# A change to a kernel

A Trainium2 kernel in raw Bass. Each change is traced through the code before it is run; then its result is given, and at the end why.

## The inputs

From the reference program:

~~~python
kernel_name = 'mk_conv_attn_hybrid_d2_conv_nchw768_r4_b6fe8a'
~~~

The reference program's inputs, by name, type and shape:

~~~text
x: float32 [4, 192, 16, 16]
L0_conv_w1: float32 [2, 8, 24, 24]
L0_conv_b1: float32 [2, 8, 24]
L0_conv_w2: float32 [2, 8, 24, 24]
L0_conv_b2: float32 [2, 8, 24]
L1_attn_w_qkv: float32 [192, 576]
L1_attn_b_qkv: float32 [576]
L1_attn_w_proj: float32 [192, 192]
L1_attn_b_proj: float32 [192]
L1_ffn_w_gate: float32 [192, 16]
L1_ffn_expert_bias: float32 [16]
L1_ffn_wg: float32 [16, 192, 384]
L1_ffn_wu: float32 [16, 192, 384]
L1_ffn_wd: float32 [16, 384, 192]
L1_ffn_swg: float32 [192, 384]
L1_ffn_swu: float32 [192, 384]
L1_ffn_swd: float32 [384, 192]
~~~

## The kernel

This version passes the check below. Parts that the changes do not touch are left out, as marked.

~~~python
from contextlib import ExitStack
import numpy as np
import concourse.bass as bass
from concourse import mybir
F32 = mybir.dt.float32
BF16 = mybir.dt.bfloat16
F16 = mybir.dt.float16
F32R = mybir.dt.float32r
I32 = mybir.dt.int32
U32 = mybir.dt.uint32
ALU = mybir.AluOpType
ACT = mybir.ActivationFunctionType
AX = mybir.AxisListType
B, C, H, W = 4, 192, 16, 16
N = H * W
TOK = B * N
NT = TOK // 128
CH = C // 2
WF = W // 2 + 1
MODES = H * WF
MA = 80
MB = MODES - MA
BLK = 24
GC = 2 * BLK
GROUPS = C // GC
IM = 64
LAMBDA = 0.01
HEADS, HD = 12, 16
QUAD = 4
QUADS = HEADS // QUAD
UNITS = 2 * QUADS
LEAD = 3
SPAN = B * UNITS
SCALE = HD ** -0.5
E, TOPK, FF = 16, 2, 384
FC = FF // 128
TILE = 128
HALF = TILE // 2
HALVES_MAX = (TOK * TOPK + E * (HALF - 1)) // HALF
TILES = (HALVES_MAX + 1) // 2 // 2 * 2 + 1
SURE = TOK * TOPK // TILE
PAIRS = (TILES - 1) // 2
assert 2 * TILES >= HALVES_MAX and 2 * TILES <= 64
assert SURE % 2 == 0 and TILES % 2 == 1
SGU = 3 * FF
GU = 2 * FF + FF
DN = FC * C
MAIN = 37856
LATE = 3
BEFORE = 3
SPECTRAL = 2 * 2 * 768 + 3 * N + 4 * C + 3 * B * C + GROUPS * 2 * GC + 2 * GROUPS * B * MODES + B * (2 * C + IM - GC) + GROUPS * 129 + 4 * MODES
assert BEFORE * GU <= E * GU - SPECTRAL
EPS = 1e-5
ROUND = 1.5 * 2 ** 23
GUESS = float(0x5f3759df)
REFINE = 3
HALVES = (range(0, NT // 2), range(NT // 2, NT))
LOGIT_PARTS = [range(2 * b, 2 * b + 2) for b in range(B)]
LAST = range(NT - 2, NT)
SHIFT_ROW = 1
WQ = 3 * 2 * C + 3 * C
DENSE_AT = (None, None, 1, 3, 7, 13)
VALUES_AT = (5, 11, 17)
OUT_AT = (9, 15, 19)
TOKENS_AT = (14, 20)
LOGITS_AT = (18, 21)
RING = (2, 3, 4)
GU_GROUPS = ((0, 3), (3, 5), (5, 8), (8, 11), (11, 13), (13, 16))
DN_GROUPS = ((0, 4), (4, 8), (8, 12), (12, 16))
LD_GU = 16 * 4 * len(GU_GROUPS)
LD_DN = 16 * len(DN_GROUPS)
FILL_SET = 2
def constants():
    h, w = np.meshgrid(np.arange(H), np.arange(W), indexing="ij")
    k1, k2 = np.meshgrid(np.arange(H), np.arange(WF), indexing="ij")
    turn = (np.outer(h.ravel(), k1.ravel()) % H) / H + (np.outer(w.ravel(), k2.ravel()) % W) / W
    angle = 2 * np.pi * turn
    forward = np.concatenate([np.cos(angle), -np.sin(angle)], 1) / np.sqrt(N)
    twice = np.where((k2.ravel() == 0) | (k2.ravel() == W // 2), 1.0, 2.0)[:, None]
    real, imag = twice * np.cos(angle).T / np.sqrt(N), -twice * np.sin(angle).T / np.sqrt(N)
    order = np.arange(N).reshape(N // 4, 4).T.ravel()
    inverse = np.zeros((128, 3, N))
    inverse[:MA, 0], inverse[:MA, 2] = real[:MA, order], imag[:MA, order]
    inverse[:MB, 1], inverse[64:64 + MB, 1] = real[MA:, order], imag[MA:, order]
    p = np.arange(128)
    f = np.concatenate([
        forward.reshape(2, 128, 2 * MODES).transpose(1, 0, 2).reshape(128, -1),
        inverse.reshape(128, -1),
        np.eye(128),
        np.tile(np.arange(128), (128, 1)),
        TOPK * (p[:, None] + 128 * np.repeat(np.arange(NT), TOPK)[None, :]) + np.arange(NT * TOPK)[None, :] % TOPK + 1,
        np.tile(HALF * np.arange(64), (128, 1)),
        TOK * TOPK + 1 + p[:, None],
    ], 1).astype(np.float32)
    before = (p[:, None] < p[None, :]) * 1.0
    upto = (p[:, None] <= p[None, :]) * 1.0
    g = np.concatenate([before, np.ones((128, 128)), upto[:, :E]], 1)
    return f, g.astype(mybir.dt.np(BF16))
F_FWD = 0
F_INV = F_FWD + 2 * 2 * MODES
F_IDENT = F_INV + 3 * N
F_IOTA = F_IDENT + 128
F_PAIR = F_IOTA + 128
F_TILE0 = F_PAIR + NT * TOPK
F_SPARE = F_TILE0 + 64
F_ALL = F_SPARE + 1
def program(nc, a, out):
    ctx = ExitStack()
    with ctx:
        def sb(name, shape, dt=F32):
            return ctx.enter_context(nc.sbuf_tensor(name, shape, dt))
        def sem(name):
            return ctx.enter_context(nc.semaphore(name))
        xhat_rows = nc.dram_tensor("xhat_rows", [TOK, C], F32).ap()
        pair_rows = nc.dram_tensor("pair_rows", [TOK * TOPK + TILE, C], F32).ap()
# ... lines 116 to 118 left out
        ident = table(F_IDENT, F_IOTA)
# ... lines 120 to 123 left out
        before, ones, upto = cb[:, 0:128], cb[:, 128:256], cb[0:E, 256:256 + E]
# ... lines 125 to 131 left out
        tok = sb("tok", [128, NT, C])
        tok_b = sb("tok_b", [128, NT, C])
        main = sb("main", [128, MAIN])
        at = [0]
        def carve(cols, start=None):
            at[0] = (at[0] if start is None else start) + cols
            assert at[0] <= MAIN, at[0]
            return main[:, at[0] - cols:at[0]]
# ... lines 140 to 202 left out
        weight = carve(NT * TOPK).rearrange("p (t k) -> p t k", t=NT)
# ... lines 204 to 235 left out
        y_out = carve(2 * C).rearrange("p (s c) -> p s c", s=2)
        assert at[0] <= after_xT
        hidden = carve(2 * FF, temporary).rearrange("p (s f) -> p s f", s=2)
        w_gu = carve(2 * 2 * GU, E * GU).rearrange("p (s h f) -> p s h f", s=2, h=2)
        w_dn = carve(2 * 2 * DN).rearrange("p (s h f) -> p s h f", s=2, h=2)
        xgT = carve(2 * 2 * TILE).rearrange("p (s k n) -> p s k n", s=2, k=2)
        assert at[0] <= x_base
        y_back = carve(NT * TOPK * C, 0).rearrange("p (t k c) -> p t k c", t=NT, k=TOPK)
        out_T = carve(B * 2 * N).rearrange("p (b k n) -> p b k n", b=B, k=2)
        def read_back(queue, t):
            queue.dma_start(y_back[:, t].rearrange("p k c -> p (k c)"),
                            pair_rows[TOPK * TILE * t:TOPK * TILE * (t + 1), :].rearrange("(p k) c -> p (k c)", k=TOPK)).then_inc(back[t], 16)
        gu_e = lambda e: main[:, bass.ds(e * GU, GU)]
        dn_e = lambda e: down_all[:, bass.ds(e * DN, DN)]
        grid = ctx.enter_context(nc.psum_tensor("grid", [128, QUAD, 512], F32))
        bank = [grid[:, i, :] for i in range(QUAD)] + [ctx.enter_context(nc.psum_tensor(f"bank{i}", [128, 512], F32)) for i in range(QUAD, 8)]
        names = """ld_fwd ld_const ld_w1 ld_w2 ld_res ld_attn ld_qkv ld_shared ld_gu ld_dn
        zeroed w_zeroed w_spread filled eps_set negated
        spec_done spec_act spec_dve hid_done hid_ready y_done y_clipped y_ready img_done img_ready
        tok_done tok_ready tok_b_ready stats_ready mv_ready std_ready rstd_ready xhat_ready
        xT_done xT_ready v_bias_ready v_bias_done out_bias_ready first_done first_ready odd_rows_set dense_done dense_ready v_done v_ready smax_done smax_ready rT_done shift_ready
        st_done exp_ready pv_done by_query_ready recip_ready den_ready norm_ready proj_done attn_ready
        stats2 mv2 refined std2 rstd2 xhat2_ready xhat2_last xhat2_stored x2T_done x2T_ready
        logits_done gap_ready other_ready route member_ready tables_ready rank_done count_done base_done end_done inv_done
        padded_ready ended_ready is_part_ready id_tile_ready experts_done expert_ready used_ready loop_act loop_dve pair_ready slot_pair_ready scattered slot_token_ready
        sg_done su_done silu_s_ready hid_s_ready shared_done shared_ready
        xg_done xgT_ready w_gu_ready w_gu_first w_dn_ready gate_up_done silu_ready hidden_ready hT_done hT_ready down_done y_out_ready
        mixed half_mixed outT_done outT_ready stored""".split()
        S = {n: sem(n) for n in names}
        ld_pix = [sem(f"ld_pix{b}") for b in range(B)]
        gathered = [sem(f"gathered{p}") for p in range(2)]
        y_stored = [sem(f"y_stored{p}") for p in range(2)]
        back = [sem(f"back{i}") for i in range(NT)]
        spread_qk = [sem(f"spread_qk{i}") for i in range(2)]
        block = ctx.enter_context(nc.Block())
        def loop_pairs(engine, step):
            with engine.Fori(1, SURE // 2) as i:
                step(2 * i, 0, i)
                step(2 * i + 1, 1, i)
            step(SURE, 0, SURE // 2)
            used = engine.value_load(used_i[0:1, 0:1], min_val=SURE, max_val=TILES)
            with engine.Fori(SURE // 2, PAIRS - 1) as i:
                with engine.If(used > 2 * i + 1):
                    step(2 * i + 1, 1, i)
                    step(2 * i + 2, 0, i + 1)
            with engine.If(used > TILES - 2):
                for t in range(TILES - 2, TILES):
                    step(t, t % 2, t // 2)
        def shared_banks(u):
            return ((2, 3), (0, 1), (6, 7), (0, 2), (1, 3), (0, 2))[u]
        def shared_down_bank(u):
            return bank[(3, 1, 7, 6)[u]]
        def x2T_bank(b):
            return bank[7 if b < 2 else 5]
        def logit_bank(part):
            return (bank[5][:, 256:256 + NT * E], bank[4][:, 0:NT * E], bank[4][:, 0:NT * E],
                    bank[7][:, 0:NT * E])[part].rearrange("p (t e) -> p t e", t=NT)
        def attend_bank(quad):
            return bank[7 if quad == B * QUADS - 1 else 6]
        def out_bank(b):
            return bank[6 if b == B - 1 else 7]
        def max_bank(n, h):
            return bank[h if n == 0 else RING[(2 * n + h - 2) % 3]]
        def score_banks(n):
            i = 2 if n == SPAN - 2 else 0
            return slice(i, i + 2)
        def dense_quads(p):
            return [m for m in (2 * p + 1, 2 * p + 2) if m < B * QUADS]
        def dense_bank(p, form):
            if p == 0:
                return bank[(5, 6)[form]][:, 0:N]
            return bank[6][:, N:2 * N] if form else bank[7][:, 0:N]
        def wait_spread(engine, m):
            p = (m - 1) // 2
            copies = sum(len(dense_copies(c)) for c in range(p % 2, p + 1, 2))
            engine.wait_ge(spread_qk[p % 2], 16 * copies)
        def dense_copies(p):
            quads = dense_quads(p)
            slot = quads[0] % (2 * QUADS)
            together = [slice(0, 2)] if len(quads) == 2 and slot + 1 < 2 * QUADS else [slice(f, f + 1) for f in range(len(quads))]
            return [(forms, part) for forms in together for part in range(2)]
        def value_bank(b, h):
            if b == 0:
                return bank[RING[h]][:, 0:C]
            return bank[6][:, N:N + C] if h else bank[7][:, 0:C]
        def spectrum_units():
            for pair in range(2):
                for b in range(2 * pair, 2 * pair + 2):
                    yield bank[(3 * pair + b % 2) % 4][0:MA, 0:2 * C], y_low[0:MA, b].rearrange("p q r c -> p (q r c)")
                yield bank[(3 * pair + 2) % 4][:, 0:2 * C], y_high[:, 2 * pair:2 * pair + 2, :].rearrange("p b c -> p (b c)")
        def load_pixels(queue, b):
            queue.dma_start(pix[:, b, 0:2 * C].rearrange("p (k c) -> p k c", k=2),
                            a["x"][b].rearrange("c h w -> (c h w)").rearrange("(k p c) -> p k c", k=2, p=128)).then_inc(ld_pix[b], 16)
        def load_blocks(queue, dst, src, sem):
            for k in range(2):
                i, o = slice(BLK * k, BLK * k + BLK), slice(BLK * k, BLK * k + BLK)
                im = slice(IM + BLK * k, IM + BLK * k + BLK)
                block_k = src.rearrange("r (q k) i o -> k r i q o", k=2)[k]
                for r in range(2):
                    queue.dma_start(dst[i, :, r, o], block_k[r]).then_inc(sem, 16)
                    queue.dma_start(dst[im, :, 1 - r, o], block_k[r]).then_inc(sem, 16)
        @block.sync
        def _(sp):
# ... lines 339 to 377 left out
            sp.dma_start(shared_dn[:, :].rearrange("p (k c) -> p k c", k=FC),
                         a["swd"].rearrange("(k p) c -> p k c", k=FC)).then_inc(S["ld_shared"], 16)
            gu_all = main[:, 0:E * GU].rearrange("p (e g) -> p e g", g=GU)
            def load_gate_up(start, end):
                for cols, rows, src, source_rows in ((slice(0, FF), slice(0, 128), "wg", slice(0, 128)),
                                                     (slice(FF, 2 * FF), slice(0, 128), "wu", slice(C - 128, C)),
                                                     (slice(2 * FF, GU), slice(64, 128), "wg", slice(128, C)),
                                                     (slice(2 * FF, GU), slice(0, 64), "wu", slice(0, C - 128))):
                    sp.dma_start(gu_all[rows, start:end, cols],
                                 a[src][start:end, source_rows, :].rearrange("e p f -> p e f")).then_inc(S["ld_gu"], 16)
            def load_down(start, end):
                sp.dma_start(down_all[:, start * DN:end * DN].rearrange("p (x c) -> p x c", c=C),
                             a["wd"][start:end].rearrange("e f c -> (e f) c").rearrange("(x p) c -> p x c", p=128)).then_inc(S["ld_dn"], 16)
            def spread_rows(p):
                if p == 0:
                    sp.wait_ge(S["odd_rows_set"], 2)
                for forms, part in dense_copies(p):
                    last = dense_quads(p)[forms.stop - 1]
                    slot = last % (2 * QUADS) + 1
                    sp.wait_ge(S["dense_ready"], 2 * p + forms.stop)
                    if last >= 2 * QUADS:
                        sp.wait_ge(S["st_done"], 2 * (last - 2 * QUADS) + 2)
                    sp.dma_start(qk_sb[0:128:2, slot - (forms.stop - forms.start):slot, part, :],
                                 dense[64 * part:64 * part + 64, p % 2, forms, :]).then_inc(spread_qk[p % 2], 16)
# ... lines 402 to 410 left out
            load_gate_up(*GU_GROUPS[2])
            spread_rows(4)
            load_gate_up(*GU_GROUPS[3])
            load_down(*DN_GROUPS[2])
            spread_rows(5)
            load_gate_up(*GU_GROUPS[4])
            load_down(*DN_GROUPS[3])
            sp.wait_ge(S["st_done"], UNITS * B)
            load_gate_up(*GU_GROUPS[5])
            sp.wait_ge(S["scattered"], 1)
            for t in range(0, NT, 2):
                read_back(sp, t)
            for b in range(B):
                sp.wait_ge(S["outT_ready"], b + 1)
                sp.dma_start(out[b].rearrange("(k p) h w -> p k (h w)", k=2), out_T[0:CH, b]).then_inc(S["stored"], 16)
            sp.wait_ge(S["stored"], 16 * B)
        @block.gpsimd
        def _(pool):
            nc.gpsimd.memset(w1, 0.0).then_inc(S["zeroed"], 1)
            nc.gpsimd.memset(b1, 0.0).then_inc(S["zeroed"], 1)
            nc.gpsimd.memset(w2, 0.0).then_inc(S["zeroed"], 1)
            nc.gpsimd.memset(pix[:, :, 2 * C:], 0.0).then_inc(S["zeroed"], 1)
            pool.wait_ge(S["zeroed"], 4)
            nc.gpsimd.memset(b1[32:IM, :], 1.0).then_inc(S["zeroed"], 1)
            pool.wait_ge(S["zeroed"], 5)
            nc.gpsimd.memset(first_bias[:, 0:1], 0.0).then_inc(S["w_zeroed"], 1)
            nc.gpsimd.memset(first_bias[:, 1:2], 1.0).then_inc(S["w_zeroed"], 1)
            nc.gpsimd.memset(v_bias, 0.0).then_inc(S["w_zeroed"], 1)
# ... lines 439 to 449 left out
            nc.gpsimd.tensor_tensor(tok_b[:, :, :], tok[:, :, :],
                                    bproj_all[:, :].unsqueeze(1).broadcast_to([128, NT, C]), ALU.add).then_inc(S["tok_b_ready"], 1)
            pool.wait_ge(S["ld_const"], 2 * 16)
            nc.gpsimd.tensor_scalar(iota_h, iota, -1.0, None, ALU.mult).then_inc(S["tables_ready"], 1)
            nc.gpsimd.tensor_scalar(first_slot_h, iota[:, 0:32], float(TILE), None, ALU.mult).then_inc(S["tables_ready"], 1)
            nc.gpsimd.tensor_copy(pair_id_h, pair_id).then_inc(S["tables_ready"], 1)
            def store_rows(t):
                pool.dma_start(xhat_rows[128 * t:128 * t + 128, :], xhat2[:, t, :]).then_inc(S["xhat2_stored"], 16)
            refined = [0]
            def refine(instruction):
                refined[0] += 1
                instruction.then_inc(S["refined"], 1)
                pool.wait_ge(S["refined"], refined[0])
            for b in range(B - 1):
# ... lines 464 to 473 left out
                for t in range(2 * b, 2 * b + 2):
                    nc.gpsimd.tensor_scalar(xhat2[:, t, :], tok[:, t, :], meanvar[:, t, 0:1], rstd[:, t:t + 1],
                                            ALU.subtract, ALU.mult).then_inc(S["xhat2_ready"], 1)
                for t in range(2 * b, 2 * b + 2):
                    pool.wait_ge(S["xhat2_ready"], t + 1)
# ... lines 479 to 484 left out
            def gather(t):
                if t >= 2:
                    pool.wait_ge(S["xg_done"], t - 1)
                pool.indirect_dma_start(xg[:, t % 2, :], None, xhat_rows,
                                        bass.IndirectOffsetOnAxis(ap=slot_token[:, t:t + 1].bitcast(U32), axis=0)).then_inc(gathered[t % 2], 16)
            def scatter(t):
                pool.wait_ge(S["y_out_ready"], t + 1)
                if t:
                    pool.wait_ge(y_stored[(t - 1) % 2], 16 * ((t - 1) // 2 + 1))
                pool.indirect_dma_start(pair_rows, bass.IndirectOffsetOnAxis(ap=slot_pair[:, t:t + 1], axis=0),
                                        y_out[:, t % 2, :], None).then_inc(y_stored[t % 2], 16)
# ... lines 496 to 503 left out
            def last_pair(t):
                scatter(t)
                scatter(t + 1)
                pool.wait_ge(y_stored[(t + 1) % 2], 16 * ((t + 1) // 2 + 1))
# ... lines 508 to 523 left out
        def _(act):
# ... lines 525 to 543 left out
            def token_major(s):
                pair, h = s // 2, s % 2
                act.wait_ge(S["tok_done"], s + 1)
                dst = tok[:, 4 * pair + h:4 * pair + h + 3:2, :].rearrange("p b (g i) -> p b g i", i=3)
                src = bank[s][:, 0:3 * 128].rearrange("p (i b g) -> p b g i", i=3, b=2)
                act.activation(dst, src, ACT.Copy).then_inc(S["tok_ready"], 1)
            def deviations(tiles, mv, std_sem):
                act.wait_ge(S[mv], tiles.stop)
                act.activation(std[:, tiles.start:tiles.stop], meanvar[:, tiles.start:tiles.stop, 1], ACT.Sqrt, bias=eps_col).then_inc(S[std_sem], 1)
            def xT_rows(b):
                act.wait_ge(S["xT_done"], b + 1)
                act.activation(xT[:, b, :, :], bank[4 + b][:, :].rearrange("p (k n) -> p k n", k=2), ACT.Copy).then_inc(S["xT_ready"], 1)
            def first_queries_keys():
                act.wait_ge(S["ld_qkv"], 16 * 20)
                act.wait_ge(S["first_done"], 1)
                for part, src in enumerate((bank[4], bank[7])):
                    act.activation(qk_sb[:, 0, part], src[:, 0:N], ACT.Identity, bias=first_bias[:, part:part + 1]).then_inc(S["first_ready"], 1)
            def dense_rows(p):
                act.wait_ge(S["dense_done"], p + 1)
                if p >= 2:
                    wait_spread(act, dense_quads(p - 2)[0])
                for form, m in enumerate(dense_quads(p)):
                    j = m % QUADS
                    act.activation(dense[:, p % 2, form, :], dense_bank(p, form), ACT.Identity, bias=dense_bias[:, j:j + 1]).then_inc(S["dense_ready"], 1)
            def values(b):
                if b == 0:
                    act.wait_ge(S["filled"], FILL_SET)
                act.wait_ge(S["v_done"], b + 1)
                if b >= 2:
                    act.wait_ge(S["pv_done"], QUADS * (b - 1))
                for h in range(2):
                    act.activation(v_sb[:, b % 2, h, :, 0:HD], value_bank(b, h).rearrange("p (h d) -> p h d", d=HD), ACT.Copy).then_inc(S["v_ready"], 1)
            def tokens_for_experts(b):
                act.wait_ge(S["x2T_done"], b + 1)
                act.activation(x2T[:, b, :, :], x2T_bank(b)[:, :].rearrange("p (k n) -> p k n", k=2), ACT.Copy).then_inc(S["x2T_ready"], 1)
            def shared_silu(u):
                act.wait_ge(S["sg_done"], u + 1)
                if u >= 2:
                    act.wait_ge(S["hid_s_ready"], u - 1)
                act.activation(silu_s[u % 2], bank[shared_banks(u)[0]][:, :], ACT.Silu).then_inc(S["silu_s_ready"], 1)
            for s in range(2):
# ... lines 585 to 621 left out
            def columns(t, p):
                act.wait_ge(S["xg_done"], t + 1)
                if not (isinstance(t, int) and t < 2):
                    act.wait_ge(S["gate_up_done"], t - 1)
                act.activation(xgT[:, p], bank[5][:, 0:256].rearrange("p (k n) -> p k n", k=2), ACT.Copy).then_inc(S["xgT_ready"], 1)
            def expert(t, h):
                return act.value_load(expert_i[0:1, bass.ds(2 * t + h, 1)], min_val=0, max_val=E - 1)
            def down_weights(t, p):
                if not (isinstance(t, int) and t < 2):
                    act.wait_ge(S["down_done"], t - 1)
                for h in range(2):
                    act.activation(w_dn[:, p, h, :], dn_e(expert(t, h)), ACT.Copy).then_inc(S["w_dn_ready"], 1)
            def gate(t, p):
                act.wait_ge(S["gate_up_done"], t + 1)
                if not (isinstance(t, int) and t < 2):
                    act.wait_ge(S["hidden_ready"], t - 1)
                act.activation(silu[:, p, :], bank[p][:, 0:FF], ACT.Silu).then_inc(S["silu_ready"], 1)
            def hidden_columns(t):
                act.wait_ge(S["hT_done"], t + 1)
                if not (isinstance(t, int) and t < 1):
                    act.wait_ge(S["down_done"], t)
                act.activation(hiddenT, bank[4][:, 0:FF], ACT.Copy).then_inc(S["hT_ready"], 1)
            def step(t, p):
                ahead = not (isinstance(t, int) and t + 2 >= TILES)
                hidden_columns(t)
                if ahead:
                    columns(t + 2, p)
                if not (isinstance(t, int) and t + 1 >= TILES):
                    gate(t + 1, 1 - p)
                if ahead:
                    down_weights(t + 2, p)
# ... lines 653 to 655 left out
            act.wait_ge(S["expert_ready"], 1)
            act.activation(w_gu[:, 0, 1, :], gu_e(expert(0, 1)), ACT.Copy).then_inc(S["w_gu_first"], 1)
            columns(0, 0)
            columns(1, 1)
            down_weights(0, 0)
            gate(0, 0)
            down_weights(1, 1)
            step(0, 0)
            step(1, 1)
            act.wait_ge(S["expert_ready"], 2)
            loop_pairs(act, lambda t, p, half: step(t, p))
            act.activation(ended_act, eps_col, ACT.Copy).then_inc(S["loop_act"], 1)
            for u in range(FC, 2 * FC - 1):
                shared_silu(u)
            act.wait_ge(S["scattered"], 1)
            for t in range(1, NT, 2):
                read_back(act, t)
            shared_silu(2 * FC - 1)
            for b in range(B):
                act.wait_ge(S["outT_done"], b + 1)
                act.activation(out_T[0:CH, b, :, :], bank[b][0:CH, :].rearrange("p (k n) -> p k n", k=2), ACT.Copy).then_inc(S["outT_ready"], 1)
        @block.vector
        def _(dve):
            vec = nc.vector
            vec.memset(eps_col, EPS).then_inc(S["eps_set"], 1)
            for b in range(B):
                dve.wait_ge(S["spec_done"], 2 * b + 2)
                vec.tensor_copy(spec[:, 2:4, b * MODES:(b + 1) * MODES],
                                bank[2 * b + 1][:, 0:2 * MODES].rearrange("p (q m) -> p q m", q=2)).then_inc(S["spec_dve"], 1)
                if b == 1:
                    for w, loaded, count in ((w1, "ld_w1", 10), (w2, "ld_w2", 9)):
                        dve.wait_ge(S[loaded], 16 * count)
                        vec.tensor_scalar(w[IM:, :, 0, :], w[IM:, :, 0, :], -1.0, None, ALU.mult).then_inc(S["negated"], 1)
            for u, (v, dst) in enumerate(spectrum_units()):
                dve.wait_ge(S["y_done"], u + 1)
# ... lines 691 to 701 left out
            def add_input(z):
                pair, jj = z // 2, z % 2
                dve.wait_ge(S["img_done"], z + 1)
                vec.tensor_tensor(img[:, pair, 384 * jj:384 * jj + 384], bank[4 + z][:, 0:384],
                                  x_res[:, pair, 384 * jj:384 * jj + 384], ALU.add).then_inc(S["img_ready"], 1)
            def statistics(tiles, sem_stats, sem_mv, ready):
                for t in tiles:
                    ready(t)
                    vec.bn_stats(stats[:, t, :], tok[:, t, :]).then_inc(S[sem_stats], 1)
                for t in tiles:
                    dve.wait_ge(S[sem_stats], t + 1)
                    vec.bn_aggr(meanvar[:, t, :], stats[:, t, :]).then_inc(S[sem_mv], 1)
            def normal(tiles, dst, part, sem_std, sem_rstd, sem_out):
                dve.wait_ge(S[sem_std], part + 1)
                vec.reciprocal(rstd[:, tiles.start:tiles.stop], std[:, tiles.start:tiles.stop]).then_inc(S[sem_rstd], 1)
                dve.wait_ge(S[sem_rstd], part + 1)
                for t in tiles:
                    vec.tensor_scalar(dst[:, t, :], tok[:, t, :], meanvar[:, t, 0:1], rstd[:, t:t + 1],
                                      ALU.subtract, ALU.mult).then_inc(S[sem_out], 1)
            def maxima(n):
                g, pair = n // 2, n % 2
                if n == 0:
                    dve.wait_ge(S["filled"], FILL_SET)
                if pair == 0 and g >= QUADS:
                    dve.wait_ge(S["rT_done"], g - QUADS + 1)
                for h in range(2):
                    dve.wait_ge(S["smax_done"], 2 * n + h + 1)
                    vec.tensor_reduce(negmax[:, g % QUADS, :, 64 * pair + 32 * h + SHIFT_ROW],
                                      max_bank(n, h).rearrange("p (q n) -> p q n", q=2), AX.X, ALU.max, negate=True).then_inc(S["smax_ready"], 1)
            def shift_queries(g):
                dve.wait_ge(S["rT_done"], g + 1)
                if g >= QUADS:
                    dve.wait_ge(S["st_done"], 2 * (g - QUADS) + 2)
                vec.tensor_tensor(q_shifted[:, g % QUADS], bank[5][:, 0:N], qk_sb[:, g % (2 * QUADS), 0], ALU.add).then_inc(S["shift_ready"], 1)
            steps = [0]
            def step(instruction):
                steps[0] += 1
                instruction.then_inc(S["route"], 1)
                dve.wait_ge(S["route"], steps[0])
            def per_tile(x, n=E):
                return x.unsqueeze(2).broadcast_to([128, NT, n])
            def put(instruction):
                steps[0] += 1
                instruction.then_inc(S["route"], 1)
            def top_two(part):
# ... lines 747 to 757 left out
                step(vec.tensor_tensor(chosen[:, sl], iota[:, 0:E].unsqueeze(1).unsqueeze(1).broadcast_to([128, len(tiles), TOPK, E]),
                                       top_f[:, sl].unsqueeze(3).broadcast_to([128, len(tiles), TOPK, E]), ALU.is_equal))
                vec.tensor_tensor(member[:, sl], chosen[:, sl, 0, :], chosen[:, sl, 1, :], ALU.add).then_inc(S["member_ready"], 1)
            def normalise(quad):
                b, j = quad // QUADS, quad % QUADS
# ... lines 763 to 773 left out
            def add_attention(b):
                dve.wait_ge(S["proj_done"], b + 1)
                if b == 0:
                    dve.wait_ge(S["tok_b_ready"], 1)
                vec.tensor_tensor(tok[:, 2 * b:2 * b + 2, :], tok_b[:, 2 * b:2 * b + 2, :],
                                  out_bank(b)[:, 0:2 * C].rearrange("p (h c) -> p h c", h=2), ALU.add).then_inc(S["attn_ready"], 1)
            def statistics_of(b):
                statistics(range(2 * b, 2 * b + 2), "stats2", "mv2", lambda t: dve.wait_ge(S["attn_ready"], t // 2 + 1))
# ... lines 782 to 823 left out
            def shared_hidden(u):
                dve.wait_ge(S["silu_s_ready"], u + 1)
                dve.wait_ge(S["su_done"], u + 1)
                if u == FC:
                    dve.wait_ge(S["shared_done"], 2)
                vec.tensor_tensor(hid_s[:, u % FC, :], silu_s[u % 2], bank[shared_banks(u)[1]][:, :], ALU.mult).then_inc(S["hid_s_ready"], 1)
            def shared_rows(u):
                dve.wait_ge(S["shared_done"], u + 1)
                vec.tensor_tensor(tok_b[:, 2 * u:2 * u + 2, :], tok[:, 2 * u:2 * u + 2, :],
                                  shared_down_bank(u)[:, 0:2 * C].rearrange("p (h c) -> p h c", h=2), ALU.add).then_inc(S["shared_ready"], 1)
            dve.wait_ge(S["count_done"], 1)
            step(vec.tensor_scalar(over[0:E, :], bank[4][0:E, 256:384], HALF / 2 - 0.5, ROUND * HALF, ALU.add, ALU.add))
# ... lines 836 to 846 left out
            step(vec.tensor_tensor(is_tile, first_slot_h.unsqueeze(1).broadcast_to([128, pairs, 32]),
                                   base_h.unsqueeze(2).broadcast_to([128, pairs, 32]), ALU.is_equal))
            vec.tensor_tensor(id_tile, is_tile, pair_id_h.unsqueeze(2).broadcast_to([128, pairs, 32]), ALU.mult).then_inc(S["id_tile_ready"], 1)
            dve.wait_ge(S["route"], steps[0])
            vec.tensor_tensor(is_part, iota_h.unsqueeze(1).broadcast_to([128, pairs, 128]),
# ... lines 852 to 856 left out
            numbers = bank[5][:, 128:160]
            vec.tensor_scalar(pair_i, numbers, 1.0, -1.0, ALU.max, ALU.add).then_inc(S["pair_ready"], 1)
            dve.wait_ge(S["pair_ready"], 1)
            vec.tensor_scalar(slot_token, pair_i, 1, None, ALU.logical_shift_right).then_inc(S["slot_token_ready"], 1)
            dve.wait_ge(S["experts_done"], 1)
            vec.tensor_scalar(expert_i[0:1, :], bank[4][0:1, 448:512], float(E - 1), None, ALU.min).then_inc(S["expert_ready"], 1)
            shared_hidden(1)
            vec.tensor_scalar(spare, numbers, 0.0, spare_row, ALU.is_equal, ALU.mult).then_inc(S["pair_ready"], 1)
            dve.wait_ge(S["pair_ready"], 2)
            vec.scalar_tensor_tensor(slot_pair, numbers, -1.0, spare, ALU.add, ALU.add).then_inc(S["slot_pair_ready"], 1)
            vec.tensor_scalar(tile_used[0:1, 0:32], bank[4][0:1, 448:512:2], float(E), None, ALU.is_lt).then_inc(S["used_ready"], 1)
            dve.wait_ge(S["used_ready"], 1)
# ... lines 869 to 871 left out
            def hidden_rows(t, p):
                dve.wait_ge(S["silu_ready"], t + 1)
                dve.wait_ge(S["gate_up_done"], t + 1)
                if not (isinstance(t, int) and t < 2):
                    dve.wait_ge(S["hT_done"], t - 1)
                vec.tensor_tensor(hidden[:, p, :], silu[:, p, :], bank[2 + p][:, 0:FF], ALU.mult).then_inc(S["hidden_ready"], 1)
            def down_rows(t, p, half):
                dve.wait_ge(S["down_done"], t + 1)
                if not (isinstance(t, int) and t < 2):
                    dve.wait_ge(y_stored[p], 16 * half)
                vec.tensor_copy(y_out[:, p, :], bank[6][:, 0:C]).then_inc(S["y_out_ready"], 1)
            def expert(t, h):
                return dve.value_load(expert_i[0:1, bass.ds(2 * t + h, 1)], min_val=0, max_val=E - 1)
            def gate_up_weights(t, p, halves=range(2)):
                if not (isinstance(t, int) and t < 2):
                    dve.wait_ge(S["gate_up_done"], t - 1)
                for h in halves:
                    vec.tensor_copy(w_gu[:, p, h, :], gu_e(expert(t, h))).then_inc(S["w_gu_ready"], 1)
            def expert_step(t, p, half):
                if not (isinstance(t, int) and t + 2 >= TILES):
                    gate_up_weights(t + 2, p)
                if not (isinstance(t, int) and t + 1 >= TILES):
                    hidden_rows(t + 1, 1 - p)
                down_rows(t, p, half)
# ... lines 896 to 902 left out
            step(vec.reciprocal(weight[:, :, 0], small[:, 2, :]))
            put(vec.tensor_tensor(weight[:, :, 1], small[:, 1, :], weight[:, :, 0], ALU.mult))
            gate_up_weights(1, 1)
            for u in range(NT // 4):
                shared_rows(u)
            hidden_rows(0, 0)
            expert_step(0, 0, 0)
            expert_step(1, 1, 0)
            dve.wait_ge(S["expert_ready"], 2)
            loop_pairs(dve, expert_step)
            vec.memset(ended_dve, 0.0).then_inc(S["loop_dve"], 1)
            def mix(t):
                a, b = (tok, tok_b) if t < NT // 2 else (tok_b, tok)
                dve.wait_ge(back[t], 16)
                vec.scalar_tensor_tensor(a[:, t, :], y_back[:, t, 0, :], weight[:, t, 0:1], b[:, t, :], ALU.mult, ALU.add).then_inc(S["half_mixed"], 1)
                dve.wait_ge(S["half_mixed"], t + 1)
                vec.scalar_tensor_tensor(b[:, t, :], y_back[:, t, 1, :], weight[:, t, 1:2], a[:, t, :], ALU.mult, ALU.add).then_inc(S["mixed"], 1)
            dve.wait_ge(S["shared_ready"], 2)
            for u in range(FC, 2 * FC - 1):
                shared_hidden(u)
            for t in range(NT // 2):
                mix(t)
            shared_hidden(2 * FC - 1)
            for t in range(NT // 2, NT):
                mix(t)
            for u in range(NT // 4, NT // 2):
                dve.wait_ge(S["mixed"], 2 * u + 2)
                shared_rows(u)
        @block.tensor
        def _(pe):
            mm, tr = nc.tensor.matmul, nc.tensor.transpose
            pe.wait_ge(S["ld_fwd"], 16)
            pe.wait_ge(S["zeroed"], 4)
            for u in range(2 * B):
                b = u // 2
                if u % 2 == 0:
                    pe.wait_ge(ld_pix[b], 16)
                for q in range(2):
                    for k in range(2):
                        col = k * C + (2 * (u % 2) + q) * GC
                        for r in range(2):
# ... lines 944 to 947 left out
            for v in range(2 * GROUPS):
# ... lines 949 to 953 left out
                else:
                    pe.wait_ge(S["spec_dve" if v % 2 else "spec_act"], B // 2 + v // 2 + 1)
                mm(bank[4 + v % 4][:, 0:2 * MODES], w1[:, q, :, :], spec[:, q, bp * 2 * MODES:(bp + 1) * 2 * MODES],
                   start=True, stop=True).then_inc(S["hid_done"], 1)
            pe.wait_ge(S["negated"], 2)
            pe.wait_ge(S["spec_act"], B)
# ... lines 960 to 990 left out
            def token_major(s):
                pair, h = s // 2, s % 2
                pe.wait_ge(S["img_ready"], 2 * (pair + 1))
                if s == 0:
                    pe.wait_ge(S["y_ready"], 6)
                for i in range(3):
                    if s == 3 and i == 0:
                        pe.wait_ge(S["out_bias_ready"], 1)
                    last = tr(bank[s][:, 128 * i:128 * i + 128], img[:, pair, 256 * i + 128 * h:256 * i + 128 * h + 128], ident)
                last.then_inc(S["tok_done"], 1)
            def xhat_T(b):
                if b == 2:
                    pe.wait_ge(S["first_ready"], 2)
                    pe.wait_ge(S["dense_ready"], 4)
                pe.wait_ge(S["xhat_ready"], 2 * b + 2)
                for k in range(2):
                    for h in range(2):
                        last = tr(bank[4 + b][:, 256 * k + 128 * h:256 * k + 128 * h + 128], xhat[:, 2 * b + h, k * (C - 128):k * (C - 128) + 128], ident)
                last.then_inc(S["xT_done"], 1)
# ... lines 1010 to 1021 left out
            def wait_evicted():
                if values_made[0]:
                    pe.wait_ge(S["v_ready"], 2 * values_made[0])
                if dense_made[0]:
                    pe.wait_ge(S["dense_ready"], dense_made[0])
# ... lines 1027 to 1062 left out
            def out_bias():
                pe.wait_ge(S["v_bias_ready"], 1)
                pe.wait_ge(S["ld_attn"], 9 * 16)
                for j in range(QUADS):
                    last = mm(bank[3][:, 0:C], v_bias_rows[:, j, :], wproj[:, j, :], start=(j == 0), stop=(j == QUADS - 1))
                last.then_inc(S["v_bias_done"], 1)
# ... lines 1069 to 1087 left out
            def maxima_rows(g):
                pe.wait_ge(S["smax_ready"], 4 * g + 4)
                wait_evicted()
                if g:
                    pe.wait_ge(S["shift_ready"], g)
                if g == B * QUADS - 1:
                    pe.wait_ge(S["member_ready"], 1)
                rows_made[0] += 1
                for qh in range(2):
                    last = tr(bank[5][:, 128 * qh:128 * qh + 128], negmax[:, g % QUADS, qh, :], ident)
                last.then_inc(S["rT_done"], 1)
# ... lines 1099 to 1230 left out
            def shared_gate_up(u, images=range(2), phases=range(2)):
                half, f = u // FC, u % FC
                cols = slice(N * images.start, N * images.stop)
                batch = slice(2 * half + images.start, 2 * half + images.stop)
                if 0 in phases:
                    for m in range(2):
                        mm(bank[shared_banks(u)[m]][:, cols], shared_gu[:, m * FF + 128 * f:m * FF + 128 * f + 128],
                           x2T[:, batch, m, :], start=True, stop=False)
                if 1 in phases:
                    for m in range(2):
                        rows = slice(64 - 64 * m, 128 - 64 * m)
                        last = mm(bank[shared_banks(u)[m]][:, cols], shared_gu[rows, 2 * FF + 128 * f:2 * FF + 128 * f + 128],
                                  x2T[rows, batch, 1 - m, :], start=False, stop=True)
                        if images.stop == 2:
                            last.then_inc(S["su_done" if m else "sg_done"], 1)
            def shared_down(u, parts=range(FC)):
                for f in parts:
                    for h in range(2):
                        t = 2 * u + h
                        last = mm(shared_down_bank(u)[:, h * C:(h + 1) * C], hid_s[:, f, 128 * (t % 4):128 * (t % 4) + 128],
                                  shared_dn[:, f * C:(f + 1) * C], start=(f == 0 and h == 0), stop=(f == FC - 1), skip_group_check=True)
                if parts.stop == FC:
                    last.then_inc(S["shared_done"], 1)
            def rank_and_count():
                pe.wait_ge(S["member_ready"], len(LOGIT_PARTS))
                rank = bank[5][:, 0:NT * E].rearrange("p (t e) -> p t e", t=NT)
                for t in range(NT):
                    last = mm(bank[4][0:E, 256:384], member[:, t, :], ones, start=(t == 0), stop=(t == NT - 1))
                last.then_inc(S["count_done"], 1)
                mm(rank, before, member, start=True, stop=False, skip_group_check=True)
                for t in range(NT - 1):
                    mm(rank[:, t + 1:, :], ones, member[:, t:t + 1, :].broadcast_to([128, NT - 1 - t, E]),
                       start=False, stop=False, skip_group_check=True)
            def base():
                pe.wait_ge(S["padded_ready"], 1)
                rank = bank[5][:, 0:NT * E].rearrange("p (t e) -> p t e", t=NT)
                mm(rank, padded[0:E, :], before[0:E, 0:E].unsqueeze(1).broadcast_to([E, NT, E]), start=False, stop=True,
                   skip_group_check=True).then_inc(S["base_done"], 1)
                mm(bank[4][0:E, 384:448], upto, padded[0:E, 0:64], start=True, stop=True).then_inc(S["end_done"], 1)
            def slot_tokens():
                pe.wait_ge(S["is_part_ready"], 1)
                pe.wait_ge(S["id_tile_ready"], 1)
                for s in range(NT * TOPK):
                    last = mm(bank[5][:, 128:160], is_part[:, s, :], id_tile[:, s, :], start=(s == 0), stop=(s == NT * TOPK - 1))
                last.then_inc(S["inv_done"], 1)
            def tile_experts():
                pe.wait_ge(S["ended_ready"], 1)
                mm(bank[4][0:1, 448:512], ones[0:E, 0:1], ended[0:E, :], start=True, stop=True).then_inc(S["experts_done"], 1)
# ... lines 1279 to 1299 left out
            low, high = range(0, FC - 1), range(FC - 1, FC)
            pe.wait_ge(S["hid_s_ready"], FC - 1)
            for u in range(NT // 4):
                shared_down(u, low)
# ... lines 1304 to 1307 left out
            def tokens_T(t, p, half):
                pe.wait_ge(gathered[p], 16 * half + 16)
                if not (isinstance(t, int) and t < 1):
                    pe.wait_ge(S["xgT_ready"], t)
                tr(bank[5][:, 0:128], xg[:, p, 0:128], ident)
                tr(bank[5][:, 128:256], xg[:, p, C - 128:C], ident).then_inc(S["xg_done"], 1)
            def gate_up_low(t, p):
                pe.wait_ge(S["xgT_ready"], t + 1)
# ... lines 1316 to 1327 left out
            def gate_up_tail(p):
                for m in range(2):
                    rows = slice(64 - 64 * m, 128 - 64 * m)
                    for h in range(2):
                        last = mm(bank[2 * m + p][HALF * h:HALF * h + HALF, 0:FF], xgT[rows, p, 1 - m, HALF * h:HALF * h + HALF],
                                  w_gu[rows, p, h, 2 * FF:], start=False, stop=True)
                last.then_inc(S["gate_up_done"], 1)
            def hidden_T(t, p):
                pe.wait_ge(S["hidden_ready"], t + 1)
                if not (isinstance(t, int) and t < 1):
                    pe.wait_ge(S["hT_ready"], t)
                for f in range(FC):
                    last = tr(bank[4][:, 128 * f:128 * f + 128], hidden[:, p, 128 * f:128 * f + 128], ident)
                last.then_inc(S["hT_done"], 1)
            def down(t, p):
                pe.wait_ge(S["hT_ready"], t + 1)
                pe.wait_ge(S["w_dn_ready"], 2 * t + 2)
                if not (isinstance(t, int) and t < 1):
                    pe.wait_ge(S["y_out_ready"], t)
                for f in range(FC):
                    for h in range(2):
                        last = mm(bank[6][HALF * h:HALF * h + HALF, 0:C], hiddenT[:, 128 * f + HALF * h:128 * f + HALF * h + HALF],
                                  w_dn[:, p, h, f * C:(f + 1) * C], start=(f == 0), stop=(f == FC - 1))
                last.then_inc(S["down_done"], 1)
            def step(t, p, half):
                more = not (isinstance(t, int) and t + 1 >= TILES)
                if more:
                    gate_up_low(t + 1, 1 - p)
                hidden_T(t, p)
                if not (isinstance(t, int) and t + 2 >= TILES):
                    tokens_T(t + 2, p, half + 1)
                if more:
                    gate_up_tail(1 - p)
                down(t, p)
            tokens_T(0, 0, 0)
            pe.wait_ge(S["hid_s_ready"], FC)
            for u in range(NT // 4):
                shared_down(u, high)
            tokens_T(1, 1, 0)
            gate_up_low(0, 0)
            gate_up_tail(0)
            step(0, 0, 0)
            step(1, 1, 0)
            pe.wait_ge(S["expert_ready"], 2)
            loop_pairs(pe, step)
            shared_gate_up(FC)
            pe.wait_ge(S["loop_act"], 1)
            pe.wait_ge(S["loop_dve"], 1)
            shared_gate_up(FC + 1)
            pe.wait_ge(S["hid_s_ready"], FC + 1)
            shared_gate_up(FC + 2)
            def out_columns(b):
                for k in range(2):
                    for h in range(2):
                        last = tr(bank[b][0:CH, 256 * k + 128 * h:256 * k + 128 * h + 128], tok_b[:, 2 * b + h, k * CH:(k + 1) * CH], ident)
                last.then_inc(S["outT_done"], 1)
            for parts in (low, high):
                pe.wait_ge(S["hid_s_ready"], FC + parts.stop)
                for u in range(NT // 4, NT // 2):
                    shared_down(u, parts)
            for b in range(B // 2):
                pe.wait_ge(S["mixed"], 2 * b + 2)
                out_columns(b)
            for b in range(B // 2, B):
                pe.wait_ge(S["shared_ready"], b + 1)
                out_columns(b)
_NAMES = {"x": "x", "w1": "L0_conv_w1", "b1": "L0_conv_b1", "w2": "L0_conv_w2", "b2": "L0_conv_b2",
          "w_qkv": "L1_attn_w_qkv", "b_qkv": "L1_attn_b_qkv", "w_proj": "L1_attn_w_proj", "b_proj": "L1_attn_b_proj",
          "w_gate": "L1_ffn_w_gate", "expert_bias": "L1_ffn_expert_bias", "wg": "L1_ffn_wg", "wu": "L1_ffn_wu",
          "wd": "L1_ffn_wd", "swg": "L1_ffn_swg", "swu": "L1_ffn_swu", "swd": "L1_ffn_swd"}
def kernel(**inputs):
    import concourse.bacc as bacc
    from concourse.bass_utils import run_bass_kernel_spmd
    nc = bacc.Bacc("TRN2", target_bir_lowering=False, num_devices=1)
    tables = constants()
    arrays = {k: np.ascontiguousarray(inputs[v]) for k, v in _NAMES.items()}
    arrays.update(tables_f32=tables[0], tables_bf16=tables[1])
    aps = {k: nc.dram_tensor(k, v.shape, mybir.dt.from_np(v.dtype), kind="ExternalInput").ap() for k, v in arrays.items()}
    out = nc.dram_tensor("out", [B, C, H, W], F32, kind="ExternalOutput").ap()
    program(nc, aps, out)
    return run_bass_kernel_spmd(nc, [arrays], core_ids=[0]).results[0]["out"]
~~~

## The check

Each version is built for the chip and then run in the instruction-level simulator with its race detector on. The run must end, and the outputs must be finite and agree with the reference within bounds. A version can fail by a data race, a semaphore race, a deadlock, NaN or inf, wrong values, a read of memory that it has not written, or a refusal by the build. The simulator fills memory that was never written with NaN and refuses most reads of bytes that still belong to an earlier tile.

## Change 1, to the kernel above

~~~diff
--- before.py
+++ after.py
@@ -70,6 +70,7 @@
 LD_GU = 16 * 4 * len(GU_GROUPS)
 LD_DN = 16 * len(DN_GROUPS)
 FILL_SET = 2
+SHARES_AHEAD = 3
 def constants():
     h, w = np.meshgrid(np.arange(H), np.arange(W), indexing="ij")
     k1, k2 = np.meshgrid(np.arange(H), np.arange(WF), indexing="ij")
@@ -245,6 +246,8 @@
         def read_back(queue, t):
             queue.dma_start(y_back[:, t].rearrange("p k c -> p (k c)"),
                             pair_rows[TOPK * TILE * t:TOPK * TILE * (t + 1), :].rearrange("(p k) c -> p (k c)", k=TOPK)).then_inc(back[t], 16)
+        def store_half(queue, k):
+            queue.dma_start(out[B - 1].rearrange("(k p) h w -> k p (h w)", k=2)[k], out_T[0:CH, B - 1, k]).then_inc(S["stored"], 16)
         gu_e = lambda e: main[:, bass.ds(e * GU, GU)]
         dn_e = lambda e: down_all[:, bass.ds(e * DN, DN)]
         grid = ctx.enter_context(nc.psum_tensor("grid", [128, QUAD, 512], F32))
@@ -260,7 +263,7 @@
         padded_ready ended_ready is_part_ready id_tile_ready experts_done expert_ready used_ready loop_act loop_dve pair_ready slot_pair_ready scattered slot_token_ready
         sg_done su_done silu_s_ready hid_s_ready shared_done shared_ready
         xg_done xgT_ready w_gu_ready w_gu_first w_dn_ready gate_up_done silu_ready hidden_ready hT_done hT_ready down_done y_out_ready
-        mixed half_mixed outT_done outT_ready stored""".split()
+        share_ready mixed outT_done outT_ready last_half_ready stored""".split()
         S = {n: sem(n) for n in names}
         ld_pix = [sem(f"ld_pix{b}") for b in range(B)]
         gathered = [sem(f"gathered{p}") for p in range(2)]
@@ -285,6 +288,8 @@
             return ((2, 3), (0, 1), (6, 7), (0, 2), (1, 3), (0, 2))[u]
         def shared_down_bank(u):
             return bank[(3, 1, 7, 6)[u]]
+        def outT_bank(b):
+            return bank[(4, 5, 1, 3)[b]]
         def x2T_bank(b):
             return bank[7 if b < 2 else 5]
         def logit_bank(part):
@@ -420,10 +425,12 @@
             sp.wait_ge(S["scattered"], 1)
             for t in range(0, NT, 2):
                 read_back(sp, t)
-            for b in range(B):
+            for b in range(B - 1):
                 sp.wait_ge(S["outT_ready"], b + 1)
                 sp.dma_start(out[b].rearrange("(k p) h w -> p k (h w)", k=2), out_T[0:CH, b]).then_inc(S["stored"], 16)
-            sp.wait_ge(S["stored"], 16 * B)
+            sp.wait_ge(S["outT_ready"], B)
+            store_half(sp, 0)
+            sp.wait_ge(S["stored"], 16 * (B + 1))
         @block.gpsimd
         def _(pool):
             nc.gpsimd.memset(w1, 0.0).then_inc(S["zeroed"], 1)
@@ -665,15 +672,26 @@
             act.wait_ge(S["expert_ready"], 2)
             loop_pairs(act, lambda t, p, half: step(t, p))
             act.activation(ended_act, eps_col, ACT.Copy).then_inc(S["loop_act"], 1)
-            for u in range(FC, 2 * FC - 1):
-                shared_silu(u)
+            def first_share(t):
+                act.wait_ge(back[t], 16)
+                act.activation(y_back[:, t, 0, :], y_back[:, t, 0, :], ACT.Copy, scale=weight[:, t, 0:1]).then_inc(S["share_ready"], 1)
+            shared_silu(FC)
             act.wait_ge(S["scattered"], 1)
             for t in range(1, NT, 2):
                 read_back(act, t)
+            shared_silu(FC + 1)
+            for t in range(SHARES_AHEAD):
+                first_share(t)
             shared_silu(2 * FC - 1)
-            for b in range(B):
+            for t in range(SHARES_AHEAD, NT):
+                first_share(t)
+            for b in range(B - 1):
                 act.wait_ge(S["outT_done"], b + 1)
-                act.activation(out_T[0:CH, b, :, :], bank[b][0:CH, :].rearrange("p (k n) -> p k n", k=2), ACT.Copy).then_inc(S["outT_ready"], 1)
+                act.activation(out_T[0:CH, b, :, :], outT_bank(b)[0:CH, :].rearrange("p (k n) -> p k n", k=2), ACT.Copy).then_inc(S["outT_ready"], 1)
+            act.wait_ge(S["outT_done"], B)
+            act.activation(out_T[0:CH, B - 1, 0, :], outT_bank(B - 1)[0:CH, 0:N], ACT.Copy).then_inc(S["outT_ready"], 1)
+            act.wait_ge(S["last_half_ready"], 1)
+            store_half(act, 1)
         @block.vector
         def _(dve):
             vec = nc.vector
@@ -912,22 +930,20 @@
             loop_pairs(dve, expert_step)
             vec.memset(ended_dve, 0.0).then_inc(S["loop_dve"], 1)
             def mix(t):
-                a, b = (tok, tok_b) if t < NT // 2 else (tok_b, tok)
-                dve.wait_ge(back[t], 16)
-                vec.scalar_tensor_tensor(a[:, t, :], y_back[:, t, 0, :], weight[:, t, 0:1], b[:, t, :], ALU.mult, ALU.add).then_inc(S["half_mixed"], 1)
-                dve.wait_ge(S["half_mixed"], t + 1)
-                vec.scalar_tensor_tensor(b[:, t, :], y_back[:, t, 1, :], weight[:, t, 1:2], a[:, t, :], ALU.mult, ALU.add).then_inc(S["mixed"], 1)
+                dve.wait_ge(S["share_ready"], t + 1)
+                vec.scalar_tensor_tensor(y_back[:, t, 1, :], y_back[:, t, 1, :], weight[:, t, 1:2], y_back[:, t, 0, :], ALU.mult, ALU.add).then_inc(S["mixed"], 1)
             dve.wait_ge(S["shared_ready"], 2)
             for u in range(FC, 2 * FC - 1):
                 shared_hidden(u)
-            for t in range(NT // 2):
+            for t in range(SHARES_AHEAD):
                 mix(t)
             shared_hidden(2 * FC - 1)
-            for t in range(NT // 2, NT):
+            for t in range(SHARES_AHEAD, NT):
                 mix(t)
             for u in range(NT // 4, NT // 2):
-                dve.wait_ge(S["mixed"], 2 * u + 2)
                 shared_rows(u)
+            dve.wait_ge(S["outT_done"], B)
+            vec.tensor_copy(out_T[0:CH, B - 1, 1, :], outT_bank(B - 1)[0:CH, N:2 * N]).then_inc(S["last_half_ready"], 1)
         @block.tensor
         def _(pe):
             mm, tr = nc.tensor.matmul, nc.tensor.transpose
@@ -1376,21 +1392,32 @@
             shared_gate_up(FC + 1)
             pe.wait_ge(S["hid_s_ready"], FC + 1)
             shared_gate_up(FC + 2)
-            def out_columns(b):
+            def out_columns(b, rows_of, begins):
                 for k in range(2):
                     for h in range(2):
-                        last = tr(bank[b][0:CH, 256 * k + 128 * h:256 * k + 128 * h + 128], tok_b[:, 2 * b + h, k * CH:(k + 1) * CH], ident)
-                last.then_inc(S["outT_done"], 1)
-            for parts in (low, high):
-                pe.wait_ge(S["hid_s_ready"], FC + parts.stop)
-                for u in range(NT // 4, NT // 2):
-                    shared_down(u, parts)
+                        last = mm(outT_bank(b)[0:CH, 256 * k + 128 * h:256 * k + 128 * h + 128], rows_of(2 * b + h)[:, k * CH:(k + 1) * CH], ident,
+                                  is_transpose=True, start=(begins and k == 0 and h == 0), stop=not begins, skip_group_check=True)
+                if not begins:
+                    last.then_inc(S["outT_done"], 1)
+            own = lambda t: tok_b[:, t, :]
+            routed = lambda t: y_back[:, t, 1, :]
+            for b in range(B // 2):
+                out_columns(b, own, True)
+            pe.wait_ge(S["hid_s_ready"], FC + low.stop)
+            for u in range(NT // 4, NT // 2):
+                shared_down(u, low)
             for b in range(B // 2):
                 pe.wait_ge(S["mixed"], 2 * b + 2)
-                out_columns(b)
+                out_columns(b, routed, False)
+            pe.wait_ge(S["hid_s_ready"], FC + high.stop)
+            for u in range(NT // 4, NT // 2):
+                shared_down(u, high)
+            for b in range(B // 2, B):
+                pe.wait_ge(S["mixed"], 2 * b + 2)
+                out_columns(b, routed, True)
             for b in range(B // 2, B):
                 pe.wait_ge(S["shared_ready"], b + 1)
-                out_columns(b)
+                out_columns(b, own, False)
 _NAMES = {"x": "x", "w1": "L0_conv_w1", "b1": "L0_conv_b1", "w2": "L0_conv_w2", "b2": "L0_conv_b2",
           "w_qkv": "L1_attn_w_qkv", "b_qkv": "L1_attn_b_qkv", "w_proj": "L1_attn_w_proj", "b_proj": "L1_attn_b_proj",
           "w_gate": "L1_ffn_w_gate", "expert_bias": "L1_ffn_expert_bias", "wg": "L1_ffn_wg", "wu": "L1_ffn_wu",
~~~

### Trace

1. Hunks in order.
- `SHARES_AHEAD = 3`.
- `store_half`: DMA of `out_T[0:CH, 3, k]` to `out[3]`, `stored` += 16.
- Semaphores: `half_mixed` goes; `share_ready` and `last_half_ready` come.
- `outT_bank(b)`: banks 4, 5, 1, 3.
- SP: three full stores, then half 0 after `outT_ready` 4; final wait 80.
- ACT: new `first_share` scales `y_back[:, t, 0]` in place by `weight[:, t, 0:1]`; `shared_silu` reordered; for b = 3 it copies only bank 3 columns 0:256, then stores half 1.
- DVE: `mix` writes `y_back[:, t, 1]`; the `mixed` wait before `shared_rows` goes; new copy of bank 3 columns 256:512.
- PE: `out_columns` accumulates two transpose passes (`tok_b`, `y_back[:, t, 1]`) in `outT_bank(b)`; `shared_down` low and high are split around them.

2. Counts. `stored`: 3 × 16 + 16 + 16 = 80 = `16 * (B + 1)`. `outT_ready`: three ACT copies plus the half copy = 4. `outT_done`: `not begins` calls for b = 0, 1 (routed), then 2, 3 (own) = 4, in b order. `share_ready` and `mixed` each get 8 from one engine. Every wait is reachable.

3. Can the tail deadlock? Trips, with FC = 3.
- ACT: silu 3 (`sg_done` 4, `hid_s_ready` 2), `scattered`, read-backs, silu 4 (`sg_done` 5, `hid_s_ready` 3), shares 0–2, silu 5 (`sg_done` 6, `hid_s_ready` 4), shares 3–7.
- DVE: hidden 3, hidden 4, mix 0–2, hidden 5, mix 3–7, rows 2, rows 3.
- PE: gate_up 3, 4, wait `hid_s_ready` 4 (hidden 3, needs only silu 3), gate_up 5, own 0–1, wait 5 (hidden 4), low, wait `mixed` 2 and 4, routed 0–1, wait 6, high, `mixed` 6 and 8, routed 2–3, `shared_ready` 3 and 4.
- `mixed` 4 needs mix 3, behind hidden 5, which needs `sg_done`/`su_done` 6, both issued by PE earlier. `shared_done` 3 and 4 come from high, after `hid_s_ready` 6. `scattered` comes from Pool, whose `scatter` waits on `y_out_ready` and `y_stored`; its increment line is left out. The printed waits form no cycle.

4. `first_share` reads `weight` on ACT. DVE writes it before its loop: `step(vec.reciprocal(weight[:, :, 0], small[:, 2, :]))`. ACT waits on `back[t]`, whose DMA follows `scattered`, which follows `y_out_ready` increments made by later DVE instructions; ACT's own loop waits on `hidden_ready` also lie later in DVE order. The fp32 `[128, 1]` scale is a pointer operand that ACT takes. `mix(t)` reads both halves after `share_ready` t + 1, which carries `back[t]` through ACT; the DMA write is covered.

5. Own pass for b = 0, 1: reads `tok_b` tiles 0–3, writes banks 4 and 5. `shared_rows(0)` and `(1)` write those tiles before DVE's loop; `pe.wait_ge(S["loop_dve"], 1)` and `hid_s_ready` 4 (behind `dve.wait_ge(S["shared_ready"], 2)`) order the read. Banks 4 and 5 were last read in the loop by ACT (`hidden_columns`, `columns`); `pe.wait_ge(S["loop_act"], 1)` precedes. No matmul touches banks 4 or 5 between the two passes: low writes `shared_down_bank(2)` = 7 and `(3)` = 6.

6. Do the accumulations hold? Only the k = 0, h = 0 transpose has start set. By the Trainium skill, page "PSUM — Partial Sum Buffer", that clears the written-bits of the whole bank on the written quadrants (0:96 = three), later matmuls overwrite where the bit is clear and add where it is set, and an fp32 transpose sets its bits. Columns 128:512 overwrite in pass one; all four add in pass two. The sum is `tok_b + w0·y0 + w1·y1`, with `tok_b = tok + shared`, equal to the old result up to summation order. The lhsT is `[128, 96]` fp32 and the output `[96, 128]`, the shapes of the old `tr`. Whether the builder accepts `is_transpose=True` with start false is not shown by the printed lines.

7. Banks 1 and 3 for routed 2, 3. `shared_banks(4)` = (1, 3): ACT reads bank 1 in silu 4, DVE bank 3 in hidden 4. PE waited `hid_s_ready` 6 before routed 2, and hidden 4 waited `silu_s_ready` 5, so both reads are complete. High writes banks 7 and 6, leaving the bits of 1 and 3 alone. Own 2, 3 wait `shared_ready` 3, 4 for `tok_b` tiles 4–7. The removed `mixed` wait guarded `tok`/`tok_b` written by the old `mix`; the new `mix` writes neither, so its removal leaves `shared_rows` reading only earlier data.

8. Copies for b = 0..2. ACT reads banks 4, 5, 1 after `outT_done` 1, 2, 3. At b = 2, PE may be writing bank 3, a different bank; DVE's `shared_rows` reads 7 and 6. `out_T` lies after `y_back` in `main`, layout unchanged.

9. Last image: two engines read bank 3.
- ACT: `act.wait_ge(S["outT_done"], B)`, then reads `outT_bank(B - 1)[0:CH, 0:N]`.
- DVE: `dve.wait_ge(S["outT_done"], B)`, then reads `outT_bank(B - 1)[0:CH, N:2 * N]`.
Does anything order them? DVE waits on no `outT_ready`. ACT's `last_half_ready` wait stands after its copy. Both are released by the one increment 3 → 4. Both cover partitions 0:96, quadrants 0–2, of one 2 KiB bank: bytes 0–1023 and 1024–2047. The same PSUM page states that ScalarE and VectorE on one bank × quadrant collide, read against read included and at disjoint columns, and that guarding must go by bank, not by address. DVE is idle after `shared_rows(3)`, which PE's last pass waits for; ACT has only the b = 2 copy ahead. The two reads are unordered on every schedule and likely overlap in time: a PSUM bank conflict.

10. Stores. SP half 0 waits `outT_ready` 4; ACT half 1 waits `last_half_ready`. `out[3]` split as `k p (h w)` gives `[96, 256]` per half, disjoint rows. Only the total 80 is waited on, so mixing SP and ACT increments leaves no ambiguous value.

11. Weighing. Counts, deadlock, SBUF hand-offs and accumulation close on quoted lines. A build refusal of the accumulating transpose would come first but rests on unseen builder behaviour. The missing order between the ACT and DVE reads of bank 3 in step 9 follows from the printed lines on every schedule. The forecast is a data race reported as a PSUM bank conflict on bank 3; the version passes only if the detector lets two reads of disjoint columns through.

Verdict before the run: it fails with a data race (chance of passing: 30 in 100).

### Result

The version failed with a data race.

~~~text
PsumBankConflict: PSUM bank conflict (core 0): Activation READ(grid) and the earlier DVE READ(grid) both use PSUM bank 3, partitions 0-31, and nothing orders them: the earlier instruction is DVE instruction #337 and engine Activation is only synchronized with DVE instructions through #336.
Prior Instruction I-2351 : DVE TensorCopy wait:S[outT_done]>=4 out=[dt.float32@main_set+4864:[[37856, 96], [1, 256]]] in=[dt.float32@grid_set+1792:[[2048, 96], [1, 256]]]  update:S[last_half_ready]++1
Current Instruction I-1365 : ACT Activation wait:S[outT_done]>=4 out=[dt.float32@main_set+4608:[[37856, 96], [1, 256]]] in=[dt.float32@grid_set+1536:[[2048, 96], [1, 256]], 0, 1, 0] func=ActivationFunctionType.Copy  update:S[outT_ready]++1
~~~

## Trying a fix

Step 9 found this fault: `Activation READ(grid)` and `DVE READ(grid)` share PSUM bank 3, and Activation is synchronized only through DVE #336, not #337. A repair must separate the banks or order the copies; moving the DVE half to bank 2 keeps both copies concurrent.

~~~diff
--- before.py
+++ after.py
@@ -289,6 +289,6 @@
         def shared_down_bank(u):
             return bank[(3, 1, 7, 6)[u]]
-        def outT_bank(b):
-            return bank[(4, 5, 1, 3)[b]]
+        def outT_bank(b, k=0):
+            return bank[2 if b == B - 1 and k == 1 else (4, 5, 1, 3)[b]]
         def x2T_bank(b):
             return bank[7 if b < 2 else 5]
@@ -944,5 +944,5 @@
                 shared_rows(u)
             dve.wait_ge(S["outT_done"], B)
-            vec.tensor_copy(out_T[0:CH, B - 1, 1, :], outT_bank(B - 1)[0:CH, N:2 * N]).then_inc(S["last_half_ready"], 1)
+            vec.tensor_copy(out_T[0:CH, B - 1, 1, :], outT_bank(B - 1, 1)[0:CH, N:2 * N]).then_inc(S["last_half_ready"], 1)
         @block.tensor
         def _(pe):
@@ -1396,6 +1396,6 @@
                 for k in range(2):
                     for h in range(2):
-                        last = mm(outT_bank(b)[0:CH, 256 * k + 128 * h:256 * k + 128 * h + 128], rows_of(2 * b + h)[:, k * CH:(k + 1) * CH], ident,
-                                  is_transpose=True, start=(begins and k == 0 and h == 0), stop=not begins, skip_group_check=True)
+                        last = mm(outT_bank(b, k)[0:CH, 256 * k + 128 * h:256 * k + 128 * h + 128], rows_of(2 * b + h)[:, k * CH:(k + 1) * CH], ident,
+                                  is_transpose=True, start=(begins and h == 0 and (k == 0 or b == B - 1)), stop=not begins, skip_group_check=True)
                 if not begins:
                     last.then_inc(S["outT_done"], 1)
~~~

ACT reads bank 3 and DVE reads bank 2, so the pair no longer collides. Bank 2 was last read by `shared_hidden(5)`, covered by PE's wait for `hid_s_ready` 6. Its first routed transpose now has start set, clearing stale bits; the own pass adds. No count or SBUF address changes. The remaining risk is a wrong-value fault in the accumulating transposes that the race hid, which seems small. Chance of passing: 88 in 100.

The patched version passed the check.

The run confirms that the two copies no longer share a bank and that the accumulating transposes still agree with the reference; the patched version was not run on a chip. The patch cures the fault, adds no order and gives up none of the split. The try's "must separate the banks or order the copies" is too narrow: reads in different quadrants of bank 3 would also not conflict.

## Why change 1 failed

The Trainium skill, page "PSUM — Partial Sum Buffer", gives the deciding rule: ScalarE and VectorE collide on one bank and quadrant, read against read and at disjoint columns included. On a chip an overlap raises the collision error and can return wrong data (not run).

Before the change ACT copied each image's whole bank alone, so no second reader needed ordering.

The trace in hindsight. Step 9 decided it. One aside in step 3 is false: `shared_hidden(3)` does not need only silu 3, it also waits on `su_done` 4 and `shared_done` 2; PE issues both before its wait on `hid_s_ready` 4, so the conclusion of no deadlock stands. The runs settle two doubts: the builder accepts `is_transpose=True` with start false (steps 6, 11), and the detector does not let two reads of disjoint columns through (step 11). The patched version keeps the two-pass accumulation of step 6 and agrees with the reference in the simulator; this settles nothing on the chip. Steps 3 and 4 rested partly on the left-out `scattered` increment.

To carry over. When the evacuation of a PSUM result is split between ScalarE and VectorE, check that the two reads fall in different banks or quadrants, or that a semaphore orders them; disjoint columns of one bank are not enough. A half that is moved to another bank and accumulates there needs its own start flag on the first matmul there, unless the written-bits of its columns are already clear or the data there is zero.
